# A change to a kernel

A Trainium2 kernel in Tile for eight cores. Each change is traced through the code before it is run; then its result is given, and at the end why.

## The inputs

From the reference program:

~~~python
kernel_name = 'mk_prb_d1_jaxref_r8_ba71ea'
~~~

The reference program's inputs, by name, type and shape, before any split over the cores:

~~~text
L0_attn_x: bfloat16 [4, 512, 256]
L0_attn_pre_norm_w: bfloat16 [256]
L0_attn_w_a: bfloat16 [256, 256]
L0_attn_w_i: bfloat16 [256, 256]
L0_attn_w_v: bfloat16 [256, 256]
L0_attn_out_proj_w: bfloat16 [256, 256]
L0_attn_decay_bias: bfloat16 [256]
L0_attn_ffn_norm_w: bfloat16 [256]
L0_attn_w_gate_up: bfloat16 [256, 2048]
L0_attn_w_down: bfloat16 [1024, 256]
L0_ffn_w_router: bfloat16 [256, 8]
L0_ffn_w_fc: bfloat16 [8, 256, 256]
L0_ffn_w_proj: bfloat16 [8, 256, 256]
~~~

## The kernel

This version passes the check below.

~~~python
import concourse.bass as bass
import concourse.tile as tile
from concourse import mybir
from concourse.libnrt import PhysicalAddress, get_dma_mask_from_physical, logical_to_physical_core_id
BF = mybir.dt.bfloat16
F32 = mybir.dt.float32
ALU = mybir.AluOpType
ACTF = mybir.ActivationFunctionType
ET = mybir.EngineType
HELD = mybir.DependencyInfo(mybir.DependencyClass.Sync, mybir.DependencyReason.DATA)
def input_shard_spec():
    return {"L0_attn_x": (("core_a", "core_b"), "hbm", None)}
def kernel(tc, ins, outs):
    nc = tc.nc
    out = outs[0]
    x = ins["L0_attn_x"].rearrange("b (t p) c -> p (b t) c", p=128)
    groups = [list(range(8))]
    V, A, G, T = nc.vector, nc.scalar, nc.gpsimd, nc.tensor
    with (
        tc.sbuf_pool(name="w", bufs=1) as wp,
        tc.sbuf_pool(name="s", bufs=1) as sp,
        tc.sbuf_pool(name="r", bufs=8) as rp,
        tc.psum_pool(name="ps", bufs=6) as pp,
        tc.psum_pool(name="acc", bufs=1) as accp,
        tc.manual_schedule(engines={ET.PE, ET.DVE, ET.Activation}),
    ):
        def ps(dt=F32):
            if dt == F32:
                return pp.tile([128, 2, 256], F32, name="ps")
            return pp.tile([128, 4, 256], BF, name="ps")
        def sb(shape, dt, name):
            return sp.tile(shape, dt, name=name)
        x_sb = sb([128, 2, 256], BF, "x_sb")
        nc.sync.dma_start(x_sb[:], x)
        wr = wp.tile([128, 2, 8], BF, name="wr")
        vecs = sb([128, 3, 2], BF, "vecs")
        w_aiv = wp.tile([128, 3, 2, 256], BF, name="w_aiv")
        def ld_vec(n, name):
            with nc.allow_non_contiguous_dma("small vectors"):
                nc.sync.dma_start(vecs[:, n, :], ins[name].rearrange("(k p) -> p k", p=128))
        with nc.allow_non_contiguous_dma("small vectors"):
            nc.scalar.dma_start(wr[:], ins["L0_ffn_w_router"].rearrange("(k p) e -> p k e", p=128))
        for j, n in ((0, "L0_attn_w_a"), (1, "L0_attn_w_i"), (2, "L0_attn_w_v")):
            if j == 1:
                ld_vec(0, "L0_attn_pre_norm_w")
            if j == 2:
                ld_vec(1, "L0_attn_decay_bias")
            nc.sync.dma_start(w_aiv[:, j, :, :], ins[n].rearrange("(k p) d -> p k d", p=128))
        wfc = [wp.tile([128, 2, 2, 256], BF, name=f"wfc{q}") for q in range(4)]
        wpj = [wp.tile([128, 2, 2, 256], BF, name=f"wpj{q}") for q in range(4)]
        wo = wp.tile([128, 2, 256], BF, name="wo")
        wgu = [wp.tile([128, 2, 2, 512], BF, name=f"wgu{h}") for h in range(2)]
        wd = wp.tile([128, 8, 256], BF, name="wd")
        def ld_fc(q):
            nc.sync.dma_start(wfc[q][:], ins["L0_ffn_w_fc"][2 * q : 2 * q + 2].rearrange("e (k p) d -> p e k d", p=128))
        def ld_pj(q):
            nc.sync.dma_start(wpj[q][:], ins["L0_ffn_w_proj"][2 * q : 2 * q + 2].rearrange("e (k p) d -> p e k d", p=128))
        ld_fc(0); ld_fc(1); ld_fc(2); ld_pj(0); ld_fc(3)
        nc.sync.dma_start(wo[:], ins["L0_attn_out_proj_w"].rearrange("(k p) d -> p k d", p=128))
        ld_pj(1); ld_pj(2); ld_pj(3)
        ld_vec(2, "L0_attn_ffn_norm_w")
        gu = ins["L0_attn_w_gate_up"].rearrange("(k p) (g h c) -> p k g h c", p=128, g=2, h=2)
        def ld_gu(h, after=None):
            for k in range(2):
                for g in range(2):
                    ld = nc.sync.dma_start(wgu[h][:, k, g], gu[:, k, g, h, :])
                    if after is not None:
                        tc.add_manual_dep(ld.ins, after.ins.name, HELD)
        ld_gu(0)
        dm = sb([128, 512], BF, "dm")
        V.memset(dm[:], 0.0)
        tiny = sb([128, 8], F32, "tiny")
        V.memset(tiny[:], 0.5)
        ones = sb([128, 128], BF, "ones")
        G.memset(ones[:], 1.0)
        ident = sb([128, 128], BF, "ident")
        G.affine_select(out=ident[:], in_=ones[:], compare_op=ALU.is_equal, fill=0.0, base=0, pattern=[[-1, 128]], channel_multiplier=1)
        eps5 = sb([128, 1], F32, "eps5")
        G.memset(eps5[:], 1e-5)
        eps11 = sb([128, 1], F32, "eps11")
        G.memset(eps11[:], 1e-11)
        eps6 = sb([128, 1], F32, "eps6")
        G.memset(eps6[:], 1e-6)
        onef = sb([128, 1], F32, "onef")
        G.memset(onef[:], 1.0)
        d1 = sb([128, 512], F32, "d1")
        G.memset(d1[:], 0.0)
        states = sb([128, 8, 2], F32, "states")
        qx = sb([128, 2, 4], F32, "qx")
        G.memset(qx[:], 1e-10)
        pick = sb([128, 16], F32, "pick")
        G.memset(pick[:], 0.0)
        vf = sb([128, 3, 2], F32, "vf")
        A.activation(tiny[:, 0:1], tiny[:, 1:2], ACTF.Sqrt)
        def dummy(n, cols=512):
            p = ps()
            for _ in range(n):
                T.matmul(p[:].rearrange("p m n -> p (m n)")[:, 0:cols], dm[:, 0:128], dm[:, 0:cols], start=True, stop=True)
        dummy(5)
        pid = G.partition_id()
        idx = nc.s_assert_within(G.snap(pid + 8 - 9 * (pid % 2)), 0, 14)
        G.memset(pick[:, bass.ds(idx, 1)], 1.0)
        mv = sb([128, 2, 2], F32, "mv")
        sts = [sb([128, 6], F32, f"st{t}") for t in range(2)]
        for t in range(2):
            V.bn_stats(sts[t][:], x_sb[:, t, :])
        for t in range(2):
            V.bn_aggr(mv[:, t, :], sts[t][:])
        sd = sb([128, 2, 2], F32, "sd")
        rg = sb([128, 2, 2], F32, "rg")
        def transposes(src, pt=None, ts=range(2)):
            pt = ps(BF) if pt is None else pt
            for t in ts:
                for k in range(2):
                    T.transpose(pt[:, k, t * 128 : t * 128 + 128], src[:, t, k * 128 : k * 128 + 128], ident[:])
            return pt
        ptx = transposes(x_sb)
        xT = sb([128, 2, 256], BF, "xT")
        dummy(2)
        V.tensor_copy(xT[:], ptx[:, 0:2, :])
        A.activation(sd[:, 1, :], mv[:, :, 1], ACTF.Sqrt, bias=eps11[:], scale=1.0 + 1e-6)
        A.activation(sd[:, 0, :], mv[:, :, 1], ACTF.Sqrt, bias=eps5[:])
        A.activation(tiny[:, 2:3], tiny[:, 1:2], ACTF.Sigmoid)
        V.reciprocal(rg[:, 1, :], sd[:, 1, :])
        V.tensor_copy(vf[:, 0:2], vecs[:, 0:2])
        hb = sb([128, 2, 256], BF, "hb")
        xnb = sb([128, 2, 256], BF, "xnb")
        for t in range(2):
            V.tensor_scalar(hb[:, t, :], x_sb[:, t, :], mv[:, t, 0:1], rg[:, 1, t : t + 1], ALU.subtract, ALU.mult)
        pth = transposes(hb, ts=(0,))
        transposes(hb, pth, (1,))
        pl = ps()[:].rearrange("p m n -> p (m n)")
        for t in range(2):
            for k in range(2):
                T.matmul(pl[:, 8 * t : 8 * t + 8], xT[:, k, t * 128 : t * 128 + 128], wr[:, k, :], start=(k == 0), stop=(k == 1))
        for k in range(2):
            T.matmul(pl[:, 16:24], ones[:], wr[:, k, :], start=(k == 0), stop=(k == 1))
        hT = sb([128, 2, 256], BF, "hT")
        V.reciprocal(rg[:, 0, :], sd[:, 0, :])
        V.tensor_scalar(xnb[:, 0, :], x_sb[:, 0, :], mv[:, 0, 0:1], rg[:, 0, 0:1], ALU.subtract, ALU.mult)
        V.tensor_scalar(hT[:, 0, :], pth[:, 0, :], vf[:, 0, 0:1], None, ALU.mult)
        A.activation(hT[:, 1, :], pth[:, 1, :], ACTF.Copy, scale=vf[:, 0, 1:2])
        V.tensor_scalar(xnb[:, 1, :], x_sb[:, 1, :], mv[:, 1, 0:1], rg[:, 0, 1:2], ALU.subtract, ALU.mult)
        nmean = sb([128, 2], F32, "nmean")
        G.tensor_scalar(nmean[:], mv[:, :, 0], -1.0, None, ALU.mult)
        lr = sb([128, 3, 8], F32, "lr")
        A.copy(lr[:], pl[:, 0:24].rearrange("p (a e) -> p a e", e=8))
        lg = sb([128, 2, 8], F32, "lg")
        lg2 = sb([128, 2, 8], F32, "lg2")
        top = sb([128, 2, 8], F32, "top")
        dv = sb([128, 2], F32, "dv")
        w12 = sb([128, 3, 2], F32, "w12")
        wt = sb([128, 2, 8], BF, "wt")
        for t in range(2):
            G.tensor_scalar(lg2[:, t, :], lr[:, 2, :], nmean[:, t : t + 1], None, ALU.mult)
        G.tensor_add(lg[:], lg2[:], lr[:, 0:2, :])
        def proj(j):
            p = ps()
            for m in range(2):
                for k in range(2):
                    T.matmul(p[:, m, :], w_aiv[:, j, k, m * 128 : m * 128 + 128], hT[:, k, :], start=(k == 0), stop=(k == 1))
            return p
        pa = proj(0)
        pi = proj(1)
        pxn = transposes(xnb)
        pv = proj(2)
        xnT = sb([128, 2, 256], BF, "xnT")
        ig = sb([128, 512], F32, "ig")
        a = sb([128, 512], F32, "a")
        ac = sb([128, 512], F32, "ac")
        sq = sb([128, 512], F32, "sq")
        msl = [slice(0, 256), slice(256, 512)]
        for m in range(2):
            A.activation(a[:, msl[m]], pa[:, m, :], ACTF.Sigmoid, bias=vf[:, 1, m : m + 1])
        for m in range(2):
            V.tensor_scalar(ac[:, msl[m]], a[:, msl[m]], 1e-10, 1.0, ALU.max, ALU.min)
        for t in range(2):
            V.max(top[:, t, :], lg[:, t, :])
        G.tensor_mul(sq[:, msl[0]], a[:, msl[0]], a[:, msl[0]])
        G.tensor_sub(dv[:], top[:, :, 0], top[:, :, 1])
        G.tensor_mul(dv[:], dv[:], rg[:, 0, :])
        G.tensor_mul(sq[:, msl[1]], a[:, msl[1]], a[:, msl[1]])
        A.activation(ig[:], pi[:].rearrange("p m n -> p (m n)"), ACTF.Sigmoid)
        A.copy(xnT[:], pxn[:, 0:2, :])
        A.activation(w12[:, 0, :], dv[:], ACTF.Sigmoid)
        A.activation(tiny[:, 3:4], tiny[:, 1:2], ACTF.Sqrt)
        iv = sb([128, 512], F32, "iv")
        w1 = sb([128, 512], F32, "w1")
        u2 = sb([128, 512], F32, "u2")
        s = sb([128, 512], F32, "s")
        yl = sb([128, 2, 256], BF, "yl")
        mine = sb([128, 2], F32, "mine")
        G.tensor_scalar(w12[:, 1, :], w12[:, 0, :], -1.0, 1.0, ALU.mult, ALU.add)
        G.tensor_sub(w12[:, 2, :], w12[:, 0, :], w12[:, 1, :])
        for t in range(2):
            G.tensor_scalar(lg2[:, t, :], lg[:, t, :], top[:, t, 1:2], w12[:, 1, t : t + 1], ALU.is_ge, ALU.mult)
            G.tensor_scalar(lg[:, t, :], lg[:, t, :], top[:, t, 0:1], w12[:, 2, t : t + 1], ALU.is_ge, ALU.mult)
        G.tensor_add(wt[:], lg[:], lg2[:])
        d1v = d1[:].rearrange("p (c q) -> p c q", q=64)[:, :, 0]
        acv = ac[:].rearrange("p (c q) -> p c q", q=64)[:, :, 0]
        cp = sb([128, 512], F32, "cp")
        V.tensor_scalar(d1v, acv, 1e10, None, ALU.mult)
        for m in range(2):
            V.tensor_tensor_scan(cp[:, msl[m]], ac[:, msl[m]], d1[:, msl[m]], 0.0, ALU.mult, ALU.max)
        for m in range(2):
            V.tensor_mul(iv[:, msl[m]], ig[:, msl[m]], pv[:, m, :])
        for m in range(2):
            V.scalar_tensor_tensor(w1[:, msl[m]], cp[:, msl[m]], 1.0, iv[:, msl[m]], ALU.min, ALU.mult)
        A.activation(s[:, msl[0]], sq[:, msl[0]], ACTF.Sqrt, bias=onef[:], scale=-1.0)
        A.activation(s[:, msl[1]], sq[:, msl[1]], ACTF.Sqrt, bias=onef[:], scale=-1.0)
        for m in range(2):
            V.scalar_tensor_tensor(u2[:, msl[m]], s[:, msl[m]], 1e-4, w1[:, msl[m]], ALU.max, ALU.mult)
        for m in range(2):
            V.tensor_tensor_scan(yl[:, m, :], ac[:, msl[m]], u2[:, msl[m]], 0.0, ALU.mult, ALU.add)
        sent = V.tensor_copy(mine[:], yl[:, :, 255])
        r = [None] * 8
        rw = [None] * 8
        hw = [None] * 8
        wB = [None] * 4
        acc = [accp.tile([128, 256], F32, name=f"acc{t}") for t in range(2)]
        def fc(e):
            q, j = divmod(e, 2)
            ph = ps()
            for m in range(2):
                for k in range(2):
                    T.matmul(ph[:, m, :], wfc[q][:, j, k, m * 128 : m * 128 + 128], xnT[:, k, :], start=(k == 0), stop=(k == 1))
            r[e] = rp.tile([128, 2, 256], BF, name="r")
            A.activation(r[e][:], ph[:], ACTF.Relu)
        def wb(q):
            pw = ps()
            for e in range(2):
                for t in range(2):
                    T.matmul(pw[:, e, t * 128 : t * 128 + 128], wt[:, t, 2 * q + e : 2 * q + e + 1].to_broadcast([128, 128]), ident[:], start=True, stop=True)
            wB[q] = sb([128, 2, 256], BF, f"wB{q}")
            A.copy(wB[q][:], pw[:])
        def rmul(e, eng):
            q, j = divmod(e, 2)
            rw[e] = rp.tile([128, 2, 256], BF, name="rw")
            eng.tensor_mul(rw[e][:], r[e][:], wB[q][:, j, :].unsqueeze(1).to_broadcast([128, 2, 256]))
        def hmul(e):
            hw[e] = rp.tile([128, 2, 256], BF, name="hw")
            V.tensor_mul(hw[e][:], rw[e][:], r[e][:])
        def pj(e, ts=range(2)):
            q, j = divmod(e, 2)
            for t in ts:
                for k in range(2):
                    T.matmul(acc[t][:], hw[e][:, k, t * 128 : t * 128 + 128], wpj[q][:, j, k, :], start=(e == 0 and k == 0), stop=False, skip_group_check=True)
        fc(0); wb(0); fc(1); fc(2); wb(1); fc(3)
        cpe = cp[:].rearrange("p (m j q) -> p m j q", m=2, q=64)
        tot = sb([128, 2, 4], F32, "tot")
        G.tensor_scalar(tot[:], cpe[:, :, :, 63], 1e-10, None, ALU.mult)
        for j in range(1, 4):
            G.tensor_mul(qx[:, :, j], qx[:, :, j - 1], tot[:, :, j - 1])
        P = sb([128, 2, 256], BF, "P")
        for m in range(2):
            G.tensor_mul(P[:, m, :].rearrange("p (j q) -> p j q", q=64), cpe[:, m], qx[:, m, :].unsqueeze(2).to_broadcast([128, 4, 64]))
        with tc.collective(replica_groups=groups, shared_outs=[states[:]], sems=1) as cc:
            (recv,) = cc.sems
            inc = cc.remote_dma_broadcast_einops(states[:], mine[:], remote_sem=recv, repeat="R p f -> S p R f")
            cc.wait_inc(recv, inc, acquire=[states[:]])
        ld_gu(1, sent)
        for q in range(2):
            ld = nc.sync.dma_start(wd[:, 4 * q : 4 * q + 4], ins["L0_attn_w_down"][512 * q : 512 * q + 512].rearrange("(k p) d -> p k d", p=128))
            tc.add_manual_dep(ld.ins, sent.ins.name, HELD)
        po = [ps() for _ in range(2)]
        def out_proj(t, y, start):
            for k in range(2):
                T.matmul(po[t][:, 0, :], y[:, k, tk[t]], wo[:, k, :], start=(start and k == 0), stop=(not start and k == 1), skip_group_check=True)
        tk = [slice(0, 128), slice(128, 256)]
        for t in range(2):
            out_proj(t, yl, True)
        fc(4); wb(2); fc(5)
        rmul(2, G); rmul(3, G)
        rmul(0, V); rmul(1, V); hmul(0)
        s_in = sb([128, 2], F32, "s_in")
        jk = sb([128, 2, 8], F32, "jk")
        yc = sb([128, 2, 256], BF, "yc")
        for m in range(2):
            V.scalar_tensor_tensor(jk[:, m], states[:, :, m], 1.0, pick[:, 0:8], ALU.mult, ALU.mult, accum_out=s_in[:, m : m + 1])
        x1 = sb([128, 2, 256], F32, "x1")
        h2 = sb([128, 2, 256], BF, "h2")
        h2T = sb([128, 2, 256], BF, "h2T")
        xf = sb([128, 2, 256], F32, "xf")
        ssq = sb([128, 2], F32, "ssq")
        junk = sb([128, 2, 256], BF, "junk")
        r2 = sb([128, 2], F32, "r2")
        for t in range(2):
            for m in range(2):
                V.tensor_scalar(yc[:, m, tk[t]], P[:, m, tk[t]], s_in[:, m : m + 1], None, ALU.mult)
            out_proj(t, yc, False)
        hmul(1)
        pj(0); pj(1)
        for t in range(2):
            V.tensor_add(x1[:, t, :], po[t][:, 0, :], xnb[:, t, :])
            A.activation(junk[:, t, :], x1[:, t, :], ACTF.Square, accum_out=ssq[:, t : t + 1])
            A.activation(ssq[:, t : t + 1], ssq[:, t : t + 1], ACTF.Sqrt, bias=eps6[:], scale=1.0 / 256)
        A.activation(tiny[:, 4:5], tiny[:, 1:2], ACTF.Silu)
        rmul(4, G); rmul(5, G)
        hmul(2)
        pj(2)
        V.tensor_copy(vf[:, 2], vecs[:, 2])
        def norm2(t):
            V.reciprocal(r2[:, t : t + 1], ssq[:, t : t + 1])
            V.tensor_scalar(h2[:, t, :], x1[:, t, :], r2[:, t : t + 1], None, ALU.mult)
            pt2 = transposes(h2, ps(BF), (t,))
            hmul(3 + t)
            for k in range(2):
                V.tensor_scalar(h2T[:, k, tk[t]], pt2[:, k, tk[t]], vf[:, 2, k : k + 1], None, ALU.mult)
        norm2(0)
        acts = [[None] * 2 for _ in range(2)]
        def gate_up(t, h, mid=None):
            pg, pu = ps(), ps()
            for g, p in ((0, pg), (1, pu)):
                p = p[:].rearrange("p m n -> p (m n)")
                for f in range(4):
                    for k in range(2):
                        T.matmul(p[:, f * 128 : f * 128 + 128], wgu[h][:, k, g, f * 128 : f * 128 + 128], h2T[:, k, tk[t]], start=(k == 0), stop=(k == 1))
            if mid is not None:
                mid()
            sl_ = rp.tile([128, 512], BF, name="silu")
            A.activation(sl_[:], pg[:].rearrange("p m n -> p (m n)"), ACTF.Silu)
            acts[t][h] = sb([128, 512], BF, f"act{t}{h}")
            V.tensor_mul(acts[t][h][:], sl_[:], pu[:].rearrange("p m n -> p (m n)"))
        def down(t, fs=range(8)):
            for f in fs:
                T.matmul(acc[t][:], acts[t][f // 4][:, (f % 4) * 128 : (f % 4) * 128 + 128], wd[:, f, :], start=False, stop=(f == 7), skip_group_check=True)
        every = [sb([128, 7, 256], BF, f"every{t}") for t in range(2)]
        fin = [sb([128, 256], BF, f"fin{t}") for t in range(2)]
        def finish(t):
            V.tensor_add(fin[t][:], acc[t][:], xf[:, t, :])
        gate_up(0, 0, lambda: norm2(1))
        hmul(5)
        fc(6); wb(3); fc(7)
        rmul(6, G); rmul(7, G)
        G.tensor_add(xf[:], x1[:], x_sb[:])
        pj(3)
        gate_up(0, 1)
        pj(4); pj(5)
        gate_up(1, 0)
        hmul(6); hmul(7)
        pj(6, (0,)); pj(7, (0,))
        down(0)
        finish(0)
        gate_up(1, 1)
        pj(6, (1,)); pj(7, (1,))
        down(1)
        finish(1)
        outv = out.rearrange("b (h t p) c -> p t (b h) c", h=2, t=2)
        with tc.collective(replica_groups=groups, shared_outs=[every[0][:], every[1][:]], sems=2, stream="out") as cc:
            recv = cc.sems
            for arm in tc.SwitchCoreId([ET.Pool, ET.SP], n=128):
                rank = arm.logical % 8
                phys = [logical_to_physical_core_id(arm.logical - rank + r, arm.node_id_4) for r in range(8)]
                masks = [get_dma_mask_from_physical(p, phys[0]) for p in phys]
                if rank == 0:
                    cc.wait_entry_barrier(synchronizes=[every[0][:], every[1][:]])
                    for t in range(2):
                        nc.sync.dma_start(outv[:, t, 0], fin[t][:])
                        cc.wait_inc(recv[t], sum(m.bit_count() for m in masks[1:]), acquire=[every[t][:]])
                        nc.sync.dma_start(outv[:, t, 1:8], every[t][:])
                else:
                    pa = PhysicalAddress.from_phys(phys[0], node_id=arm.node_id_4)
                    for t in range(2):
                        cc.remote_dma(every[t][:, rank - 1, :], fin[t][:], remote_sem=recv[t], pid=pa.pnc, routing_id=pa.rid, dma_engine_mask=masks[rank])
~~~

## The check

Each version is built for the chip and then run in the instruction-level simulator with its race detector on. The run must end, and the outputs must be finite and agree with the reference within bounds. A version can fail by a data race, a semaphore race, a deadlock, NaN or inf, wrong values, a read of memory that it has not written, or a refusal by the build. The simulator fills memory that was never written with NaN and refuses most reads of bytes that still belong to an earlier tile. Tile gives a tile its slot at its first write; tiles of one tag take their slots in the order in which the code first writes them, while other ready work may be reordered; a deadlock over slots is found when the kernel is built.

## Change 1, to the kernel above

~~~diff
--- before.py
+++ after.py
@@ -1,3 +1,4 @@
+from contextlib import ExitStack
 import concourse.bass as bass
 import concourse.tile as tile
 from concourse import mybir
@@ -22,7 +23,8 @@
         tc.sbuf_pool(name="r", bufs=8) as rp,
         tc.psum_pool(name="ps", bufs=6) as pp,
         tc.psum_pool(name="acc", bufs=1) as accp,
-        tc.manual_schedule(engines={ET.PE, ET.DVE, ET.Activation}),
+        ExitStack() as es,
+        tc.manual_schedule(engines={ET.PE, ET.DVE, ET.Activation, ET.Pool}),
     ):
         def ps(dt=F32):
             if dt == F32:
@@ -67,6 +69,9 @@
                     if after is not None:
                         tc.add_manual_dep(ld.ins, after.ins.name, HELD)
         ld_gu(0)
+        states = sb([128, 8, 2], F32, "states")
+        every = [sb([128, 7, 256], BF, f"every{t}") for t in range(2)]
+        cc = es.enter_context(tc.collective(replica_groups=groups, shared_outs=[states[:], every[0][:], every[1][:]], sems=3))
         dm = sb([128, 512], BF, "dm")
         V.memset(dm[:], 0.0)
         tiny = sb([128, 8], F32, "tiny")
@@ -85,7 +90,6 @@
         G.memset(onef[:], 1.0)
         d1 = sb([128, 512], F32, "d1")
         G.memset(d1[:], 0.0)
-        states = sb([128, 8, 2], F32, "states")
         qx = sb([128, 2, 4], F32, "qx")
         G.memset(qx[:], 1e-10)
         pick = sb([128, 16], F32, "pick")
@@ -100,6 +104,7 @@
         pid = G.partition_id()
         idx = nc.s_assert_within(G.snap(pid + 8 - 9 * (pid % 2)), 0, 14)
         G.memset(pick[:, bass.ds(idx, 1)], 1.0)
+        tk = [slice(0, 128), slice(128, 256)]
         mv = sb([128, 2, 2], F32, "mv")
         sts = [sb([128, 6], F32, f"st{t}") for t in range(2)]
         for t in range(2):
@@ -122,13 +127,15 @@
         A.activation(sd[:, 0, :], mv[:, :, 1], ACTF.Sqrt, bias=eps5[:])
         A.activation(tiny[:, 2:3], tiny[:, 1:2], ACTF.Sigmoid)
         V.reciprocal(rg[:, 1, :], sd[:, 1, :])
-        V.tensor_copy(vf[:, 0:2], vecs[:, 0:2])
         hb = sb([128, 2, 256], BF, "hb")
         xnb = sb([128, 2, 256], BF, "xnb")
         for t in range(2):
             V.tensor_scalar(hb[:, t, :], x_sb[:, t, :], mv[:, t, 0:1], rg[:, 1, t : t + 1], ALU.subtract, ALU.mult)
-        pth = transposes(hb, ts=(0,))
-        transposes(hb, pth, (1,))
+        V.tensor_copy(vf[:, 0:2], vecs[:, 0:2])
+        pth = [ps(BF) for _ in range(2)]
+        for t in range(2):
+            for k in range(2):
+                T.transpose(pth[k][:, 0, tk[t]], hb[:, t, k * 128 : k * 128 + 128], ident[:])
         pl = ps()[:].rearrange("p m n -> p (m n)")
         for t in range(2):
             for k in range(2):
@@ -138,22 +145,23 @@
         hT = sb([128, 2, 256], BF, "hT")
         V.reciprocal(rg[:, 0, :], sd[:, 0, :])
         V.tensor_scalar(xnb[:, 0, :], x_sb[:, 0, :], mv[:, 0, 0:1], rg[:, 0, 0:1], ALU.subtract, ALU.mult)
-        V.tensor_scalar(hT[:, 0, :], pth[:, 0, :], vf[:, 0, 0:1], None, ALU.mult)
-        A.activation(hT[:, 1, :], pth[:, 1, :], ACTF.Copy, scale=vf[:, 0, 1:2])
+        V.tensor_scalar(hT[:, 0, :], pth[0][:, 0, :], vf[:, 0, 0:1], None, ALU.mult)
+        A.activation(hT[:, 1, :], pth[1][:, 0, :], ACTF.Copy, scale=vf[:, 0, 1:2])
         V.tensor_scalar(xnb[:, 1, :], x_sb[:, 1, :], mv[:, 1, 0:1], rg[:, 0, 1:2], ALU.subtract, ALU.mult)
         nmean = sb([128, 2], F32, "nmean")
         G.tensor_scalar(nmean[:], mv[:, :, 0], -1.0, None, ALU.mult)
         lr = sb([128, 3, 8], F32, "lr")
         A.copy(lr[:], pl[:, 0:24].rearrange("p (a e) -> p a e", e=8))
         lg = sb([128, 2, 8], F32, "lg")
-        lg2 = sb([128, 2, 8], F32, "lg2")
         top = sb([128, 2, 8], F32, "top")
-        dv = sb([128, 2], F32, "dv")
-        w12 = sb([128, 3, 2], F32, "w12")
+        ge = sb([128, 2, 2, 8], F32, "ge")
+        dv = sb([128, 2, 2], F32, "dv")
+        w12 = sb([128, 2, 2], F32, "w12")
         wt = sb([128, 2, 8], BF, "wt")
-        for t in range(2):
-            G.tensor_scalar(lg2[:, t, :], lr[:, 2, :], nmean[:, t : t + 1], None, ALU.mult)
-        G.tensor_add(lg[:], lg2[:], lr[:, 0:2, :])
+        mb = nmean[:].unsqueeze(2).to_broadcast([128, 2, 8])
+        cb = lr[:, 2:3, :].to_broadcast([128, 2, 8])
+        G.tensor_mul(lg[:], cb, mb)
+        G.tensor_add(lg[:], lg[:], lr[:, 0:2, :])
         def proj(j):
             p = ps()
             for m in range(2):
@@ -172,17 +180,24 @@
         msl = [slice(0, 256), slice(256, 512)]
         for m in range(2):
             A.activation(a[:, msl[m]], pa[:, m, :], ACTF.Sigmoid, bias=vf[:, 1, m : m + 1])
-        for m in range(2):
-            V.tensor_scalar(ac[:, msl[m]], a[:, msl[m]], 1e-10, 1.0, ALU.max, ALU.min)
+        V.tensor_scalar(ac[:, msl[0]], a[:, msl[0]], 1e-10, 1.0, ALU.max, ALU.min)
         for t in range(2):
             V.max(top[:, t, :], lg[:, t, :])
+        V.tensor_scalar(ac[:, msl[1]], a[:, msl[1]], 1e-10, 1.0, ALU.max, ALU.min)
+        for j in range(2):
+            V.tensor_tensor(ge[:, j], lg[:], top[:, :, j : j + 1].to_broadcast([128, 2, 8]), ALU.is_ge)
+        G.tensor_sub(dv[:, 0, :], top[:, :, 0], top[:, :, 1])
+        G.tensor_sub(dv[:, 1, :], top[:, :, 1], top[:, :, 0])
+        G.tensor_mul(dv[:], dv[:], rg[:, 0:1, :].to_broadcast([128, 2, 2]))
+        G.tensor_sub(ge[:, 1], ge[:, 1], ge[:, 0])
         G.tensor_mul(sq[:, msl[0]], a[:, msl[0]], a[:, msl[0]])
-        G.tensor_sub(dv[:], top[:, :, 0], top[:, :, 1])
-        G.tensor_mul(dv[:], dv[:], rg[:, 0, :])
+        for j in range(2):
+            G.tensor_mul(ge[:, j], ge[:, j], w12[:, j, :].unsqueeze(2).to_broadcast([128, 2, 8]))
+        G.tensor_add(wt[:], ge[:, 0], ge[:, 1])
         G.tensor_mul(sq[:, msl[1]], a[:, msl[1]], a[:, msl[1]])
         A.activation(ig[:], pi[:].rearrange("p m n -> p (m n)"), ACTF.Sigmoid)
         A.copy(xnT[:], pxn[:, 0:2, :])
-        A.activation(w12[:, 0, :], dv[:], ACTF.Sigmoid)
+        A.activation(w12[:], dv[:], ACTF.Sigmoid)
         A.activation(tiny[:, 3:4], tiny[:, 1:2], ACTF.Sqrt)
         iv = sb([128, 512], F32, "iv")
         w1 = sb([128, 512], F32, "w1")
@@ -190,12 +205,6 @@
         s = sb([128, 512], F32, "s")
         yl = sb([128, 2, 256], BF, "yl")
         mine = sb([128, 2], F32, "mine")
-        G.tensor_scalar(w12[:, 1, :], w12[:, 0, :], -1.0, 1.0, ALU.mult, ALU.add)
-        G.tensor_sub(w12[:, 2, :], w12[:, 0, :], w12[:, 1, :])
-        for t in range(2):
-            G.tensor_scalar(lg2[:, t, :], lg[:, t, :], top[:, t, 1:2], w12[:, 1, t : t + 1], ALU.is_ge, ALU.mult)
-            G.tensor_scalar(lg[:, t, :], lg[:, t, :], top[:, t, 0:1], w12[:, 2, t : t + 1], ALU.is_ge, ALU.mult)
-        G.tensor_add(wt[:], lg[:], lg2[:])
         d1v = d1[:].rearrange("p (c q) -> p c q", q=64)[:, :, 0]
         acv = ac[:].rearrange("p (c q) -> p c q", q=64)[:, :, 0]
         cp = sb([128, 512], F32, "cp")
@@ -245,7 +254,7 @@
             for t in ts:
                 for k in range(2):
                     T.matmul(acc[t][:], hw[e][:, k, t * 128 : t * 128 + 128], wpj[q][:, j, k, :], start=(e == 0 and k == 0), stop=False, skip_group_check=True)
-        fc(0); wb(0); fc(1); fc(2); wb(1); fc(3)
+        fc(0); wb(0); fc(1); wb(1); fc(2); fc(3)
         cpe = cp[:].rearrange("p (m j q) -> p m j q", m=2, q=64)
         tot = sb([128, 2, 4], F32, "tot")
         G.tensor_scalar(tot[:], cpe[:, :, :, 63], 1e-10, None, ALU.mult)
@@ -254,10 +263,8 @@
         P = sb([128, 2, 256], BF, "P")
         for m in range(2):
             G.tensor_mul(P[:, m, :].rearrange("p (j q) -> p j q", q=64), cpe[:, m], qx[:, m, :].unsqueeze(2).to_broadcast([128, 4, 64]))
-        with tc.collective(replica_groups=groups, shared_outs=[states[:]], sems=1) as cc:
-            (recv,) = cc.sems
-            inc = cc.remote_dma_broadcast_einops(states[:], mine[:], remote_sem=recv, repeat="R p f -> S p R f")
-            cc.wait_inc(recv, inc, acquire=[states[:]])
+        inc = cc.remote_dma_broadcast_einops(states[:], mine[:], remote_sem=cc.sems[2], repeat="R p f -> S p R f")
+        cc.wait_inc(cc.sems[2], inc, acquire=[states[:]])
         ld_gu(1, sent)
         for q in range(2):
             ld = nc.sync.dma_start(wd[:, 4 * q : 4 * q + 4], ins["L0_attn_w_down"][512 * q : 512 * q + 512].rearrange("(k p) d -> p k d", p=128))
@@ -266,12 +273,10 @@
         def out_proj(t, y, start):
             for k in range(2):
                 T.matmul(po[t][:, 0, :], y[:, k, tk[t]], wo[:, k, :], start=(start and k == 0), stop=(not start and k == 1), skip_group_check=True)
-        tk = [slice(0, 128), slice(128, 256)]
         for t in range(2):
             out_proj(t, yl, True)
-        fc(4); wb(2); fc(5)
-        rmul(2, G); rmul(3, G)
-        rmul(0, V); rmul(1, V); hmul(0)
+        rmul(0, V)
+        rmul(2, G)
         s_in = sb([128, 2], F32, "s_in")
         jk = sb([128, 2, 8], F32, "jk")
         yc = sb([128, 2, 256], BF, "yc")
@@ -288,22 +293,23 @@
             for m in range(2):
                 V.tensor_scalar(yc[:, m, tk[t]], P[:, m, tk[t]], s_in[:, m : m + 1], None, ALU.mult)
             out_proj(t, yc, False)
-        hmul(1)
-        pj(0); pj(1)
+        wb(2); fc(4)
+        V.tensor_copy(vf[:, 2], vecs[:, 2])
+        hmul(0)
         for t in range(2):
             V.tensor_add(x1[:, t, :], po[t][:, 0, :], xnb[:, t, :])
             A.activation(junk[:, t, :], x1[:, t, :], ACTF.Square, accum_out=ssq[:, t : t + 1])
             A.activation(ssq[:, t : t + 1], ssq[:, t : t + 1], ACTF.Sqrt, bias=eps6[:], scale=1.0 / 256)
+        pj(0)
+        fc(5)
+        rmul(1, V)
         A.activation(tiny[:, 4:5], tiny[:, 1:2], ACTF.Silu)
-        rmul(4, G); rmul(5, G)
-        hmul(2)
-        pj(2)
-        V.tensor_copy(vf[:, 2], vecs[:, 2])
+        rmul(3, G); rmul(4, G)
         def norm2(t):
             V.reciprocal(r2[:, t : t + 1], ssq[:, t : t + 1])
             V.tensor_scalar(h2[:, t, :], x1[:, t, :], r2[:, t : t + 1], None, ALU.mult)
             pt2 = transposes(h2, ps(BF), (t,))
-            hmul(3 + t)
+            hmul(1 + t)
             for k in range(2):
                 V.tensor_scalar(h2T[:, k, tk[t]], pt2[:, k, tk[t]], vf[:, 2, k : k + 1], None, ALU.mult)
         norm2(0)
@@ -324,18 +330,18 @@
         def down(t, fs=range(8)):
             for f in fs:
                 T.matmul(acc[t][:], acts[t][f // 4][:, (f % 4) * 128 : (f % 4) * 128 + 128], wd[:, f, :], start=False, stop=(f == 7), skip_group_check=True)
-        every = [sb([128, 7, 256], BF, f"every{t}") for t in range(2)]
         fin = [sb([128, 256], BF, f"fin{t}") for t in range(2)]
         def finish(t):
             V.tensor_add(fin[t][:], acc[t][:], xf[:, t, :])
         gate_up(0, 0, lambda: norm2(1))
-        hmul(5)
+        pj(1); pj(2)
+        hmul(3)
         fc(6); wb(3); fc(7)
-        rmul(6, G); rmul(7, G)
+        rmul(5, G); rmul(6, G); rmul(7, G)
         G.tensor_add(xf[:], x1[:], x_sb[:])
-        pj(3)
         gate_up(0, 1)
-        pj(4); pj(5)
+        hmul(4); hmul(5)
+        pj(3); pj(4); pj(5)
         gate_up(1, 0)
         hmul(6); hmul(7)
         pj(6, (0,)); pj(7, (0,))
@@ -346,19 +352,18 @@
         down(1)
         finish(1)
         outv = out.rearrange("b (h t p) c -> p t (b h) c", h=2, t=2)
-        with tc.collective(replica_groups=groups, shared_outs=[every[0][:], every[1][:]], sems=2, stream="out") as cc:
-            recv = cc.sems
-            for arm in tc.SwitchCoreId([ET.Pool, ET.SP], n=128):
-                rank = arm.logical % 8
-                phys = [logical_to_physical_core_id(arm.logical - rank + r, arm.node_id_4) for r in range(8)]
-                masks = [get_dma_mask_from_physical(p, phys[0]) for p in phys]
-                if rank == 0:
-                    cc.wait_entry_barrier(synchronizes=[every[0][:], every[1][:]])
-                    for t in range(2):
-                        nc.sync.dma_start(outv[:, t, 0], fin[t][:])
-                        cc.wait_inc(recv[t], sum(m.bit_count() for m in masks[1:]), acquire=[every[t][:]])
-                        nc.sync.dma_start(outv[:, t, 1:8], every[t][:])
-                else:
-                    pa = PhysicalAddress.from_phys(phys[0], node_id=arm.node_id_4)
-                    for t in range(2):
-                        cc.remote_dma(every[t][:, rank - 1, :], fin[t][:], remote_sem=recv[t], pid=pa.pnc, routing_id=pa.rid, dma_engine_mask=masks[rank])
+        recv = cc.sems
+        for arm in tc.SwitchCoreId([ET.Pool, ET.SP], n=128):
+            rank = arm.logical % 8
+            phys = [logical_to_physical_core_id(arm.logical - rank + r, arm.node_id_4) for r in range(8)]
+            masks = [get_dma_mask_from_physical(p, phys[0]) for p in phys]
+            if rank == 0:
+                cc.wait_entry_barrier(synchronizes=[every[0][:], every[1][:]])
+                for t in range(2):
+                    nc.sync.dma_start(outv[:, t, 0], fin[t][:])
+                    cc.wait_inc(recv[t], sum(m.bit_count() for m in masks[1:]), acquire=[every[t][:]])
+                    nc.sync.dma_start(outv[:, t, 1:8], every[t][:])
+            else:
+                pa = PhysicalAddress.from_phys(phys[0], node_id=arm.node_id_4)
+                for t in range(2):
+                    cc.remote_dma(every[t][:, rank - 1, :], fin[t][:], remote_sem=recv[t], pid=pa.pnc, routing_id=pa.rid, dma_engine_mask=masks[rank])
~~~

### Trace

1. Hunks, in order.
   - Imports `ExitStack`; adds `ExitStack() as es`; `ET.Pool` joins the manually scheduled engines.
   - `states` and `every` move up, and one collective with `sems=3` is entered early into `cc`.
   - The old late `states` line goes; `tk` moves up.
   - The `vf` copy moves below the `hb` loop. `pth` becomes two PSUM tiles of tag "ps".
   - `hT` reads `pth[0]` and `pth[1]`.
   - `lg2` goes. `ge` [128,2,2,8] comes; `dv` becomes [128,2,2]; `w12` becomes [128,2,2]; `lg` is formed with broadcasts.
   - The `ac` clamps are split around `V.max`. `ge`, `dv` and `wt` are computed here, and the sigmoid of `w12` stays lower down.
   - The old `w12`/`lg2`/`wt` block goes.
   - `wb(1)` precedes `fc(2)`.
   - The broadcast uses `cc.sems[2]`; its own context goes.
   - `fc`, `wb`, `rmul`, `hmul`, `pj` are reordered in two places.
   - The output exchange uses `cc.sems[0]` and `[1]` of the same collective, without `stream="out"`.

2. Early collective. Does anything use `states` or `every` before they exist? `states = sb(...)` and `every = [...]` stand directly above `es.enter_context(tc.collective(...))`. Three semaphores are asked for. The broadcast and its wait use index 2; the loop `for t in range(2)` uses `recv[0]` and `recv[1]`. No index is shared, so increments of the broadcast cannot meet the wait of a fin transfer. `states` is filled by the remote broadcast, followed by `cc.wait_inc(cc.sems[2], inc, acquire=[states[:]])`, before V reads `states[:, :, m]`. How the builder treats a collective held open over this much other work is not printed, and the verdict does not rest on it.

3. `pth`. `T.transpose(pth[k][:, 0, tk[t]], hb[:, t, k*128 : k*128+128], ident[:])` for t=0,1 and k=0,1 fills columns 0..255 of index 0 in both tiles. V reads `pth[0][:, 0, :]`, ScalarE reads `pth[1][:, 0, :]`: every byte read is written. Each tile is 4*256*2 = 2048 bytes, one bank, so the two readers now sit in different banks. `tk` is defined above at its new place. `vf[:, 0:2]` is still written before `hT` in the V stream.

4. Slots of tag "ps". Six buffers; the first writes run dummy, dummy, `ptx`, `pth0`, `pth1`, `pl`, then pa, pi, pxn, pv. Tile `pa` can take a dummy's slot, `pi` the other dummy's, `pxn` that of `ptx` after `xT`, and `pv` one of the `pth` after `hT`. None of these readers waits on a later PE write. Later `po` holds two, leaving four; `gate_up` needs two and `pt2` one. No cycle shows.

5. New router operands. `cb = lr[:, 2:3, :].to_broadcast([128, 2, 8])` and `mb` from `nmean` [128,2] are SBUF, as Pool requires. `G.tensor_mul(lg[:], cb, mb)` gives [128,2,8]; `G.tensor_add` adds `lr[:, 0:2, :]` in place. `lr` is written by `A.copy` above it, `nmean` by Pool above it. `lg` is then complete before `V.max`.

6. `ge` and `dv`. For j=0 V writes `lg >= top[:, :, 0]`, for j=1 `lg >= top[:, :, 1]`; `G.tensor_sub(ge[:, 1], ge[:, 1], ge[:, 0])` leaves only the second expert. `dv[:, 0]` is top0 minus top1, `dv[:, 1]` its negative, both scaled by `rg[:, 0:1, :]`, written earlier by the V reciprocal. The arithmetic agrees with the old weights: sigmoid of d and of -d sum to one.

7. Who writes `w12` before its first read? The first line naming the tile after its creation is
   `G.tensor_mul(ge[:, j], ge[:, j], w12[:, j, :].unsqueeze(2).to_broadcast([128, 2, 8]))`,
   run for j=0 (`w12[:, 0, :]`, two floats per partition) and j=1 (`w12[:, 1, :]`). Then `G.tensor_add(wt[:], ge[:, 0], ge[:, 1])`, the second `sq` product, the `ig` sigmoid and the `xnT` copy follow. Only after those comes `A.activation(w12[:], dv[:], ACTF.Sigmoid)`. There is no other writer: the old `G.tensor_scalar(w12[:, 1, :], ...)` lines are removed.

8. Could dependency tracking turn this round? Dependencies come from the access history as instructions are traced. When the Pool multiply is traced the history of `w12` is empty, so no read-after-write edge arises; the later activation receives a write-after-read edge and must follow the multiply. Pool, now manually scheduled, keeps its written order too. ScalarE also cannot overtake: its write waits on the read. In the passing code all reads of `w12` stood below the activation, and the same Pool work now stands above it.

9. What does the read meet? The tile has `bufs=1` and a tag of its own, and gets its slot at its first write, which comes later. The multiply reads bytes that nothing in this kernel wrote under that name: NaN fill or an earlier tile's bytes. The check names this a read of memory that was not written. If it were let through, NaN would enter `ge`, `wt`, `wB` and then `acc`, so an output NaN is the secondary form.

10. Remaining reorderings. `rmul(0, V)` needs `r[0]` and `wB[0]`, `rmul(2, G)` needs `r[2]` and `wB[1]`: from `fc(0); wb(0); fc(1); wb(1); fc(2); fc(3)`, present. `rmul(4, G)` follows `wb(2); fc(4)`. `hmul(1)` in `norm2(0)` follows `rmul(1, V)`; `hmul(2)` in `norm2(1)` follows `rmul(2, G)`; `hmul(3)` follows `rmul(3, G)`. `pj(0)` is still the first write of each `acc` with `start=True`, and it precedes `pj(1)`. Tags "r", "rw", "hw" use eight slots each. `vf[:, 2]` is written before `norm2(0)`. These close.

11. The lifting of `rmul(2, G)` behind the Pool-side wait for `states` only orders Pool work later, and the wait depends on `mine`, which V computes without Pool work after that wait. No cycle arises there.

12. Weighing. The unwritten `w12` read holds on every schedule, early in the kernel, on all eight cores, before any exchange of data could fail. A build refusal over a tile read before it has a slot is possible, but the printed facts name the read itself. The forecast is a failure by a read of memory never written.

Verdict before the run: it reads memory that it has not written, or goes out of bounds (chance of passing: 3 in 100).

### Result

The version read memory that it had not written, or went out of bounds.

~~~text
concourse.bass_interp.WorkerFailure: Worker process crashed during simulation: 1 (exit code 1), 2 (exit code 1), 3 (exit code 1), 4 (exit code 1), 5 (exit code 1), 6 (exit code 1), 7 (exit code 1), 8 (exit code 1)
Worker 1 raised RuntimeError: Attempt to read data for sbuf tensor w12_265 (id: 52) accessed memory that's uninitialized
(The other workers' errors are in this exception's `raised`, and on stderr.)
~~~

## Trying a fix

Steps 7 to 9 found this. The message's `w12_265` is tile `w12`, and the RuntimeError printed for worker 1 names its read. A repair must trace the one sigmoid that writes `w12` before both Pool multiplies of `ge`, while `wt` still comes after them.

~~~diff
--- before.py
+++ after.py
@@ -192,11 +192,11 @@
         G.tensor_sub(ge[:, 1], ge[:, 1], ge[:, 0])
         G.tensor_mul(sq[:, msl[0]], a[:, msl[0]], a[:, msl[0]])
-        for j in range(2):
-            G.tensor_mul(ge[:, j], ge[:, j], w12[:, j, :].unsqueeze(2).to_broadcast([128, 2, 8]))
-        G.tensor_add(wt[:], ge[:, 0], ge[:, 1])
         G.tensor_mul(sq[:, msl[1]], a[:, msl[1]], a[:, msl[1]])
         A.activation(ig[:], pi[:].rearrange("p m n -> p (m n)"), ACTF.Sigmoid)
         A.copy(xnT[:], pxn[:, 0:2, :])
         A.activation(w12[:], dv[:], ACTF.Sigmoid)
+        for j in range(2):
+            G.tensor_mul(ge[:, j], ge[:, j], w12[:, j, :].unsqueeze(2).to_broadcast([128, 2, 8]))
+        G.tensor_add(wt[:], ge[:, 0], ge[:, 1])
         A.activation(tiny[:, 3:4], tiny[:, 1:2], ACTF.Sqrt)
         iv = sb([128, 512], F32, "iv")
~~~

The multiplies now get a read-after-write edge on `w12`, whose input `dv` is finished earlier on Pool. The sigmoid needs no Pool work behind them, so no wait runs in a circle, and `wb(0)` still finds `wt` written. No tile or slot is added. The remaining risk is a fault hidden until now in the single early collective, where the broadcast and the output exchange share one entry barrier. That keeps the chance well below certainty. Chance of passing: 77 in 100.

The patched version passed the check.

The run confirms the cause and the patch, and shows no second fault behind the first; the patched version was not run on a chip. The patch cures the fault. It gives up a small part of the change: the Pool multiplies of `ge` and the sum `wt` now stand behind the second `sq` product. Moving the three ScalarE lines above the multiplies instead would keep the change's Pool order.

## Why change 1 failed

The deciding rule is that dependencies follow traced order, and the check fails a read of memory that the version has not written. The first half is Tile's dependency tracking; the second is the check as printed. A write traced below a read can only be ordered behind it, whether or not Pool is in `manual_schedule`.

The earlier passing kernel wrote `w12[:, 0, :]` by the activation, then rows 1 and 2 on Pool, each row before any line used it.

A chip would be harmed too, by the code: the multiply would take whatever bytes lie there as router weights, and `wt` would carry them into `wB` and `acc` (not run).

The trace in hindsight. The forecast was right; steps 7 and 8 decided it.

Step 1 is off in "reordered in two places": beside the `wb(1)` line, three hunks reorder these calls. Nothing rests on the count.

Step 4 is false in "dummy, dummy, `ptx`": `dummy(5)` comes first, then `ptx = transposes(x_sb)`, then `dummy(2)`. The six tiles are the same, so its conclusion is untouched.

Step 11 is false in "The lifting of `rmul(2, G)` behind the Pool-side wait": `cc.wait_inc` by default executes nothing and holds no engine, and `rmul(2, G)` already stood after it in the passing kernel.

Step 12 left a build refusal open; the result settles that the kernel was built and failed in simulation. Step 2 said that the builder's handling of the long-open collective is not printed; the patched version, which keeps it, passed.

To carry over. When a block that reads a tile is moved up, check that each operand's writer still stands above it in the code; a writer further down, on whatever engine, is ordered after the read, not before it.
